# A change to a kernel

A Trainium2 kernel in raw Bass. Each change is traced through the code before it is run; then its result is given, and at the end why.

## The inputs

From the reference program:

~~~python
kernel_name = 'mk_xattn_seq_d2_seqx_r4_9b0c7c'
~~~

The reference program's inputs, by name, type and shape:

~~~text
x: float32 [16, 256, 256]
ctx_1024: float32 [16, 77, 256]
mask_BxS_ff1: float32 [16, 256]
L0_xattn_sa_wq: float32 [256, 256]
L0_xattn_sa_wk: float32 [256, 256]
L0_xattn_sa_wv: float32 [256, 256]
L0_xattn_sa_wo: float32 [256, 256]
L0_xattn_ca_wq: float32 [256, 256]
L0_xattn_ca_wk: float32 [256, 256]
L0_xattn_ca_wv: float32 [256, 256]
L0_xattn_ca_wo: float32 [256, 256]
L0_xattn_ff_w1: float32 [1024, 256]
L0_xattn_ff_b1: float32 [1024]
L0_xattn_ff_w2: float32 [256, 1024]
L0_xattn_ff_b2: float32 [256]
L0_xattn_ln1_g: float32 [256]
L0_xattn_ln1_b: float32 [256]
L0_xattn_ln2_g: float32 [256]
L0_xattn_ln2_b: float32 [256]
L0_xattn_ln3_g: float32 [256]
L0_xattn_ln3_b: float32 [256]
L1_xattn_Wq: float32 [256, 256]
L1_xattn_bq: float32 [256]
L1_xattn_Wk: float32 [256, 256]
L1_xattn_bk: float32 [256]
L1_xattn_Wv: float32 [256, 256]
L1_xattn_bv: float32 [256]
L1_xattn_Wg: float32 [512, 256]
L1_xattn_bg: float32 [256]
~~~

## The kernel

This version passes the check below. Parts that the changes do not touch are left out, as marked.

~~~python
from contextlib import ExitStack
import concourse.bass as bass
from concourse import mybir
F32 = mybir.dt.float32
F32R = mybir.dt.float32r
BF16 = mybir.dt.bfloat16
I32 = mybir.dt.int32
ACT = mybir.ActivationFunctionType
ALU = mybir.AluOpType
AX = mybir.AxisListType
P = 128
B = 16
S = 256
SC = 77
D = 256
H = 16
DH = D // H
F = 1024
KT = D // P
# ... lines 20 to 22 left out
CT = B * SC
G = 4
SCALE = 1.0 / 16.0
MASK = -1e10
EPS = 1e-6
TINY = 1e-30
ROOT_BITS, ROOT_SLOPE, ROOT_SHIFT = float(0x5F1FFFF9), -0.703952253, 2.38924456 * 0.703952253
# ... lines 30 to 35 stand in the diff
def f32(ap):
    return ap.bitcast(F32)
def atleast(eng, s, v):
    if not (isinstance(v, int) and v <= 0):
        eng.wait_ge(s, v)
class Sems:
    def __init__(self, nc):
        self.nc, self.held, self.n = nc, [], 0
    def stage(self, fn, *args, **kw):
        made = fn(self.nc, *args, **kw)
# ... lines 46 to 49 left out
    def __call__(self, name):
        self.n += 1
        self.held.append(self.nc.alloc_semaphore(f"{name}_{self.n}"))
        return self.held[-1]
def placed(nc, ctx, t, name, shape, ty):
    t.place[name] = -(-nc.sbuf_base // 32) * 32
    return ctx.enter_context(nc.sbuf_tensor(name, shape, ty))
def mm3(pe, out, a, b, kts, start=True, stop=True):
    last = None
    seq = [(kt, x, y) for kt in kts for x, y in ((0, 0), (1, 0), (0, 1))]
# ... lines 60 to 65 stand in the diff
    A = lambda n: a["L0_xattn_" + n]
    NC = len(CCH)
    NTOK = (CT + P - 1) // P
# ... lines 69 to 75 stand in the diff
    cwk = [sb(f"cwk{i}", [P, KT, D], F32R) for i in range(2)]
    cwv = [sb(f"cwv{i}", [P, KT, D], F32R) for i in range(2)]
    wvv = [sb(f"wvv{i}", [P, KT, 2 * D], F32R) for i in range(2)]
    wkq = [sb(f"wkq{i}", [P, KT, D], F32R) for i in range(2)]
    wqg = sb("wqg", [P, 2, KT, D], F32R)
    parts = sb("parts", [P, 3, B, KT, SC], BF16)
    rest = [sb(f"rest{i}", [P, 512], F32) for i in range(2)]
    fold = sb("fold", [P, B, 2, KT, SCE], F32R)
    at = lambda n, s, ty, place: nc.alloc_sbuf_tensor_at("x_" + n, s, ty, offset=t.place[place])
    vs = [at(f"vs{i}", [P, H, 2 * DH], F32, place) for i, place in enumerate(("raw_ca_wq", "raw_ca_wo"))]
    vv = [at(f"vv{i}", [P, 2, 2 * D], F32R, place) for i, place in enumerate(("ca_wq0", "ca_wo0"))]
    const_zeroed, const_made = sem("const_zeroed"), sem("const_made")
    colv = sb("colv", [P, 4], F32)
# ... lines 89 to 95 stand in the diff
    small, c_loaded = sem("x_small"), [sem("x_ctx") for _ in range(NC)]
    names = ("pads", "ones", "ch", "cl", "wh", "wl", "k", "kp1", "kr", "kp2", "kp3", "wkq", "wkqh", "wkql", "a", "ah", "al", "w2", "w2h", "w2l", "wqg",
             "wqgh", "wqgl", "vec", "colv", "rowa", "rowb", "rowh", "rowl", "cb", "cbf", "cbh", "cbl", "vv", "vvh", "vvl", "vs", "vsc")
    (s_pads, s_ones, s_ch, s_cl, s_wh, s_wl, s_k, s_kp1, s_kr, s_kp2, s_kp3, s_wkq, s_wkqh, s_wkql, s_a, s_ah, s_al, s_w2, s_w2h, s_w2l, s_wqg,
     s_wqgh, s_wqgl, s_vec, s_colv, s_rowa, s_rowb, s_rowh, s_rowl, s_cb, s_cbf, s_cbh, s_cbl, s_vv, s_vvh, s_vvl, s_vs,
# ... lines 101 to 108 stand in the diff
    byb = lambda v, c0, cn: v[:, c0:c0 + cn].rearrange("p (b s) -> p b s", s=SC)
    with nc.Block() as block:
        @block.sync
        def _(sp):
            src = a["ctxT"].rearrange("(k p) c -> p k c", p=P)
            for i, (c0, cn) in enumerate(CCH):
                sp.dma_start(cf[:, :, c0:c0 + cn], src[:, :, c0:c0 + cn]).then_inc(c_loaded[i], 16)
# ... lines 116 to 118 left out
            for i in range(2):
                sp.dma_start(t.x[i][:], a["xT"][i].rearrange("(k p) s -> p k s", p=P)).then_inc(t.x_loaded[i], 16)
            for n, v in t.rows.items():
                sp.dma_start(v[:], A(n).partition_broadcast(P)).then_inc(small, 16)
# ... lines 123 to 131 stand in the diff
            for i in range(NTOK):
                r = rows_of(i)
# ... lines 134 to 141 left out
            sp.wait_ge(small, 16 * (len(t.rows) + len(t.cols) + 1 + 2))
        @block.tensor
        def _(pe):
            mt = nc.tensor.matmul
# ... lines 146 to 153 left out
            pe.wait_ge(w_loaded["wkT"], 16)
            pe.wait_ge(w_loaded["wqT"], 16)
            square(0, "wkT", "wqT").then_inc(s_wkq, 1)
            for n in range(KT * NC):
                ot, c = divmod(n, NC)
                c0, cn = CCH[c]
                if n == 0:
                    pe.wait_ge(s_wl, 1)
# ... lines 162 to 166 left out
            pe.wait_ge(w_loaded["wvT"], 16)
            pe.wait_ge(w_loaded["wg2"], 16)
            square(1, "wvT", "wg2").then_inc(s_w2, 1)
            pe.wait_ge(small, 16 * (len(t.rows) + len(t.cols) + 1 + 2))
            bq, bk, bv = t.cols["bq"], t.cols["bk"], t.cols["bv"]
            for ot in range(KT):
                plain(vec[:, ot:ot + 1], lambda kt: raw["wqT"][:, kt, ot * P:(ot + 1) * P], lambda kt: bk[:, kt:kt + 1])
                plain(vec[:, 2 + ot:3 + ot], lambda kt: raw["wkT"][:, kt, ot * P:(ot + 1) * P], lambda kt: bq[:, kt:kt + 1])
            plain(vec[0:1, 4:5], lambda kt: bq[:, kt:kt + 1], lambda kt: bk[:, kt:kt + 1])
# ... lines 176 to 185 stand in the diff
                mm3(nc.tensor, kps[n % 2][:, 0:cn], lambda x, kt: wkq[x][:, kt, ot * P:(ot + 1) * P],
                    lambda y, kt: (ch, cl)[y][:, kt, c0:c0 + cn], range(KT)).then_inc(s_a, 1)
            pe.wait_ge(s_colv, 1)
            for c, (c0, cn) in enumerate(CCH):
                if c < 2:
                    pe.wait_ge(s_al, KT * NC - 1 + c)
                atleast(pe, s_cbf, c - 1)
# ... lines 193 to 199 stand in the diff
                atleast(pe, s_vvl, i - 1)
                mm3(nc.tensor, tps[i % 2][0:r, :], lambda x, kt: (ch, cl)[x][:, kt, tok], lambda y, kt: wvv[y][:, kt, :], range(KT)).then_inc(s_vv, 1)
                atleast(pe, s_vsc, i)
                mm3(nc.tensor, vps[0:r, 0:D], lambda x, kt: (ch, cl)[x][:, kt, tok], lambda y, kt: cwv[y][:, kt, :],
                    range(KT)).then_inc(s_vs, 1)
        @block.scalar
        def _(act):
            for n, w in (("wkT", a["WkT"]), ("wqT", a["WqT"]), ("cwk", A("ca_wk")), ("wvT", a["WvT"]), ("wg2", a["L1_xattn_Wg"][D:2 * D, :])):
                act.dma_start(raw[n], lay(w)).then_inc(w_loaded[n], 16)
            act.dma_start(bgr[:], a["L1_xattn_bg"].unsqueeze(0)).then_inc(small, 16)
            act.dma_start(bvr[:], a["L1_xattn_bv"].unsqueeze(0)).then_inc(small, 16)
            def weight_high(i):
# ... lines 212 to 217 stand in the diff
                nc.scalar.activation(ch[:, :, c0:c0 + cn], cf[:, :, c0:c0 + cn], ACT.Copy).then_inc(s_ch, 1)
            for n in range(KT * NC):
                ot, c = divmod(n, NC)
                c0, cn = CCH[c]
                act.wait_ge(s_k, n + 1)
# ... lines 223 to 234 stand in the diff
                c0, cn = CCH[c]
# ... lines 236 to 243 stand in the diff
            act.wait_ge(s_rowb, 1)
            nc.scalar.activation(row[:, 0, :], rowf[:], ACT.Copy).then_inc(s_rowh, 1)
            act.wait_ge(s_wqg, 1)
            nc.scalar.activation(wqg[:, 0, :, :], two(fps[0]), ACT.Copy).then_inc(s_wqgh, 1)
            for i in range(NTOK):
                r = rows_of(i)
# ... lines 250 to 260 stand in the diff
            def weight_low(i):
                n, hi, lo, s = split[i]
                dve.wait_ge(s_wh, i + 1)
                nc.vector.scalar_tensor_tensor(lo, raw[n], s, f32(hi), ALU.mult, ALU.subtract).then_inc(s_wl, 1)
            weight_low(0)
            for c, (c0, cn) in enumerate(CCH):
                dve.wait_ge(s_ch, c + 1)
                nc.vector.tensor_tensor(cl[:, :, c0:c0 + cn], cf[:, :, c0:c0 + cn], f32(ch[:, :, c0:c0 + cn]), ALU.subtract).then_inc(s_cl, 1)
            for n in range(KT * NC):
                ot, c = divmod(n, NC)
                c0, cn = CCH[c]
                dve.wait_ge(s_kp1, n + 1)
# ... lines 273 to 278 stand in the diff
            nc.vector.tensor_scalar(colv[:, 0:2], vec[:, 0:2], SCALE, None, ALU.mult)
            nc.vector.tensor_scalar(cb0[:], vec[0:1, 4:5], 1.0, None, ALU.mult)
            nc.vector.tensor_scalar(colv[:, 2:4], vec[:, 2:4], 1.0, None, ALU.mult).then_inc(s_colv, 1)
            nc.vector.tensor_copy(rowf[:, 0:D], bvr[:])
# ... lines 283 to 296 stand in the diff
            for c, (c0, cn) in enumerate(CCH):
                dve.wait_ge(s_cbh, c + 1)
                nc.vector.tensor_tensor(cb[:, c0 // SC:(c0 + cn) // SC, 1, 0:SC], byb(cbf, c0, cn), f32(cb[:, c0 // SC:(c0 + cn) // SC, 0, 0:SC]),
                                        ALU.subtract).then_inc(s_cbl, 1)
            dve.wait_ge(s_rowh, 1)
            nc.vector.tensor_tensor(row[:, 1, :], rowf[:], f32(row[:, 0, :]), ALU.subtract).then_inc(s_rowl, 1)
            dve.wait_ge(s_wqgh, 1)
            nc.vector.tensor_tensor(wqg[:, 1, :, :], two(fps[0]), f32(wqg[:, 0, :, :]), ALU.subtract).then_inc(s_wqgl, 1)
            dve.wait_ge(s_ones, 2)
            for i in range(NTOK):
                r = rows_of(i)
                dve.wait_ge(s_vvh, i + 1)
                nc.vector.tensor_tensor(vv[i % 2][0:r, 1, :], tps[i % 2][0:r, :], f32(vv[i % 2][0:r, 0, :]), ALU.subtract).then_inc(s_vvl, 1)
# ... lines 310 to 323 stand in the diff
            pool.wait_ge(const_zeroed, 3)
            for m in (t.ident, t.identb):
# ... lines 326 to 329 left out
            for n in range(KT * NC):
                ot, c = divmod(n, NC)
                c0, cn = CCH[c]
# ... lines 333 to 358 stand in the diff
    pT = [sb(f"pT{i}", [P, 512], F32) for i in range(NPT)]
    tr = [sb(f"tr{i}", [P, 512], F32) for i in range(2)]
    rc = [sb(f"rc{i}", [P, 16], F32) for i in range(2)]
    on = [sb(f"on{i}", [P, 8, 2, DH], F32) for i in range(2)]
# ... lines 363 to 410 left out
    cb = [gat(f"cb{i}", [1, 2, SCE], F32R, "a_xh0", i * row_bytes) for i in range(ND)]
# ... lines 412 to 417 left out
    turned_rows = lambda c: bank1 if c < LONE_H else bank0
    xo = lambda c: pair[0] if c < LONE_XO else pair[(c - LONE_XO + 1) % 2]
# ... lines 420 to 432 stand in the diff
    c_shifted = [sem("c_shift_rows") for _ in range(2)]
    c_wh, c_wl = sem("c_weight_high"), sem("c_weight_low")
    names = ("z", "zr", "h", "ht", "xh", "xl", "q", "p1", "r1", "p2", "p3", "score", "max", "mt", "mh", "ml", "scoreT", "exp",
             "av", "tr", "rc", "on", "nt", "oh", "ol", "y", "res", "stat", "agg", "dev", "z2", "z2r", "h2", "ht2",
             "kept", "fxh", "fxl", "up", "hh", "hid", "hl", "down", "fres", "fstat", "fagg", "rest_dev", "fdev")
    (c_z, c_zr, c_h, c_ht, c_xh, c_xl, c_q, c_p1, c_r1, c_p2, c_p3, c_s, c_max, c_mt, c_mh, c_ml, c_st, c_exp, c_av, c_tr,
     c_rc, c_on, c_nt, c_oh, c_ol, c_y, c_res, c_stat, c_agg, c_dev, c_z2, c_z2r, c_h2, c_ht2,
     c_kept, c_fxh, c_fxl, c_up, c_hh, c_hid, c_hl, c_down, c_fres, c_fstat, c_fagg, c_rest_dev, c_fdev) = (sem("c_" + n) for n in names)
    g_wqg, g_row = sem("g_weights"), sem("g_row")
    g_fold, g_value = [sem("g_fold") for _ in range(ND)], [sem("g_values") for _ in range(ND)]
    stored = [sem("out_stored") for _ in range(2)]
    names = ("nmr", "half", "onef", "one", "pad", "z", "zg", "h", "ht", "xh", "xl", "sc", "max", "exp", "rec", "p", "pt", "pth", "ptl",
             "gates", "xo", "fact", "gated", "fin")
    (g_nmr, g_half, g_onef, g_one, g_pad, g_z, g_zg, g_h, g_ht, g_xh, g_xl, g_sc, g_max, g_exp, g_rec, g_p, g_pt, g_pth, g_ptl,
     g_gates, g_xo, g_fact, g_gated, g_fin) = (sem("g_" + n) for n in names)
    real = lambda b: 0 <= b < B
    two = lambda v: v[:].rearrange("p (k s) -> p k s", k=KT)
# ... lines 450 to 488 left out
    with nc.Block() as block:
        @block.sync
        def _(sp):
            def load_x(c):
                atleast(sp, s_xl, c - 1)
                sp.dma_start(x[c % 2][:], xT_dram[c].rearrange("(k p) s -> p k s", p=P)).then_inc(x_loaded[c % 2], 16)
            def load_stacks(c):
                sp.wait_ge(s_p3, c + 1)
# ... lines 497 to 510 stand in the diff
                atleast(sp, c_st, V * (c - NSTK + 1))
                row = 0
                for n in (3, 2, 1):
                    for term in range(n):
                        sp.dma_start(skx[c % NSTK][row + term:row + n * DH:n].rearrange("r h s -> r (h s)"),
                                     d.kc[:, term, c].rearrange("(d e) x -> d e x", d=DH)).then_inc(c_stacked[c % NSTK], 16)
                    row += n * DH
            def load_values(c):
                if c < NSTK:
                    sp.wait_ge(s_av, 4 * (B - NSTK + c + 1))
                atleast(sp, c_av, 4 * (c - NSTK + 1))
                sp.dma_start(vc[c % NSTK].rearrange("p h c -> p (h c)"), d.vc[c * SC:(c + 1) * SC]).then_inc(c_stacked[c % NSTK], 16)
            def load_feed_weights(i):
                rows = slice(i * P, (i + 1) * P) if i < KT else slice((i - KT) * 4 * P, (i - KT + 1) * 4 * P)
                src = (w1_dram if i < KT else w2_dram)[rows].rearrange("(k p) c -> p k c", p=P)
                sp.dma_start(raw_w[i][:].rearrange("p a b -> p (a b)").rearrange("p (k c) -> p k c", k=src.shape[1]), src).then_inc(c_loaded[i], 16)
            def load_queries(c):
                sp.wait_ge(c_p3, c + 1)
                row = 0
                for term, n in ((0, 3), (1, 2), (2, 1)):
                    for i in range(n):
# ... lines 532 to 542 stand in the diff
                        for w, src in t.next_weights:
                            sp.dma_start(w[:], src).then_inc(raw_loaded, 16)
                    sp.dma_start(t.res[:, QT * (n + 2):QT * (n + 2) + QT, :], x_dram[n + 2]).then_inc(res_loaded[n % 2], 16)
# ... lines 546 to 555 left out
            def load_gated(c):
# ... lines 557 to 562 left out
                sp.dma_start(f32(cb[c % ND][:].rearrange("o x s -> o (x s)")), d.cb[:, c * 2 * SCE:(c + 1) * 2 * SCE]).then_inc(g_fold[c % ND], 16)
                if c >= ND:
                    sp.wait_ge(g_xo, c - ND + 1)
                sp.dma_start(f32(gvv[c % ND][0:SC].rearrange("p x c -> p (x c)")), d.vv[c * SC:(c + 1) * SC]).then_inc(g_value[c % ND], 16)
# ... lines 567 to 569 left out
            for c in range(ND):
                load_gated(c)
                sp.dma_start(f32(gvv[c][SC:SCE].rearrange("p x c -> p (x c)")), d.row).then_inc(g_row, 16)
# ... lines 573 to 580 left out
        def _(pe):
            mt = nc.tensor.matmul
            def scores(g):
# ... lines 584 to 596 left out
                last.then_inc(s_s, 1)
            def turn_max(c):
                if not real(c):
                    return
                pe.wait_ge(s_max, U * (c + 1))
                pe.wait_ge(s_vev, min(c + 3, B))
                atleast(pe, c_xl, c - (B - 3))
                nc.tensor.transpose(bank0[:, 0:P], nm[c % 2][:], t.ident[:]).then_inc(s_mt, 1)
            def scores_turned(g):
# ... lines 606 to 618 left out
                last.then_inc(s_st, 1)
            def values(rr):
# ... lines 621 to 624 left out
                if rr == 0:
                    pe.wait_ge(v_ones, NVP)
                pe.wait_ge(s_sel, 3 * rr + 3)
                if r == 0:
                    pe.wait_ge(s_vev, c + 1)
# ... lines 630 to 632 left out
                for i in range(4):
                    mt(avps[j][32 * i:32 * i + 32, col:col + S], vpad[c % NVP][:, 0, 4 * r + i, :],
                       pT[(3 * rr + i // 2) % NPT][:, i % 2 * S:i % 2 * S + S], start=True, stop=False, skip_group_check=True)
                for i in range(4):
                    last = mt(avps[j][32 * i:32 * i + 32, col + P:col + S], vpad[c % NVP][:, 1, 4 * r + i, :],
# ... lines 638 to 644 stand in the diff
                    atleast(pe, s_vev, c)
                    atleast(pe, s_ml, c - 2)
                    atleast(pe, s_res, c - 5)
                w, ot = divmod(i, 2)
                last = mm3(nc.tensor, misc[:, i * S:(i + 1) * S], lambda a, kt: (wq, wk)[w][a][:, kt, ot * P:(ot + 1) * P],
                           lambda a, kt: (xh, xl)[a][c % 2][:, kt, :], range(KT))
                if i == 3:
                    last.then_inc(s_qk, 1)
            def project_v(c, kt_):
                if not real(c):
# ... lines 655 to 660 stand in the diff
                    last.then_inc(s_v, 1)
            def project_out(c, qt):
                if not real(c):
                    return
                if qt == 0:
                    pe.wait_ge(s_ol, c + 1)
                    pe.wait_ge(s_r1, min(c + 6, B))
# ... lines 668 to 689 left out
            def turn_h(c):
# ... lines 691 to 693 left out
                if c == 0:
                    pe.wait_ge(s_vev, B)
                pe.wait_ge(s_ml, min(B - 2 + c, B))
# ... lines 697 to 833 left out
            def gated_turn_h(c):
# ... lines 835 to 837 left out
                rows = turned_rows(c)
# ... lines 839 to 925 left out
        def _(act):
            def x_high(c):
                if not real(c):
                    return
                atleast(act, x_loaded[c % 2], 16 * (c // 2))
# ... lines 931 to 937 stand in the diff
                    act.wait_ge(stacked[(c - 2) % NSTK], 16 * 12 * ((c - 2) // NSTK + 1))
                nc.scalar.activation(parts[c % 2][:, :, 0, :, :], misc[:].rearrange("p (w k s) -> p w k s", w=2, k=KT),
                                     ACT.Copy).then_inc(s_p1, 1)
            def spread_v(c):
                if not real(c):
                    return
                act.wait_ge(s_v, c + 1)
                atleast(act, s_av, 4 * (c - NVP + 1))
                nc.scalar.activation(vpad[c % NVP][:, :, :, 0:DH], bank0.rearrange("p (k h d) -> p k h d", k=QT, d=DH),
                                     ACT.Copy).then_inc(s_vev, 1)
            def shift_high(c):
                if not real(c):
                    return
                act.wait_ge(s_mt, c + 1)
                atleast(act, shifted[c % 2], 16 * (c // 2))
                nc.scalar.activation(mT[c % 2][0:2 * H], bank0[0:2 * H, 0:P], ACT.Copy).then_inc(s_mh, 1)
            def shift_rows(c):
                if not real(c):
                    return
                act.wait_ge(s_ml, c + 1)
                act.dma_start(sq[c % NSTK][KS:KX].rearrange("r h s -> r (h s)"), mT[c % 2][:]).then_inc(shifted[c % 2], 16)
            def exps(g):
                if not real(g // U):
                    return
                act.wait_ge(s_st, g + 1)
                atleast(act, s_av, (g - NPT) // 3 + 1)
                nc.scalar.activation(pT[g % NPT][:], stps[g % 2][:], ACT.Exp).then_inc(s_exp, 1)
            def o_high(c):
# ... lines 966 to 968 left out
                atleast(act, s_y, c)
                nc.scalar.activation(oh[:], o[c % 2][:], ACT.Copy).then_inc(s_oh, 1)
# ... lines 971 to 978 stand in the diff
                if s == 3:
                    shift_rows(n - 1)
# ... lines 981 to 991 left out
            def centred_scale(c, z, done, before, rstd):
# ... lines 993 to 997 left out
                last.then_inc(done, 1)
            def cross_x_high(c):
# ... lines 1000 to 1002 left out
                if c == 0:
                    act.wait_ge(s_v, B - 1)
                atleast(act, c_q, c)
                nc.scalar.activation(cxh[:], two(hy), ACT.Copy).then_inc(c_xh, 1)
            def fx_high(c):
# ... lines 1008 to 1010 left out
                if c == 0:
                    act.wait_ge(s_v, B)
                    act.wait_ge(s_av, 4 * B)
                atleast(act, c_up, FT * (c - 1))
                nc.scalar.activation(fxh[c % 2][:], two(hy), ACT.Copy).then_inc(c_fxh, 1)
            def cross_part_one(c):
# ... lines 1017 to 1019 left out
                if c < 2:
                    act.wait_ge(stacked[(c + 2) % NSTK], 16 * 12 * (B // NSTK))
# ... lines 1022 to 1058 left out
            def weight_high(i):
                src, w, hi, lo = pieces[i]
                act.wait_ge(c_loaded[w], 16)
                if i == 0:
                    act.wait_ge(s_v, B)
                if i == 2 * KT:
                    act.wait_ge(s_av, 4 * B)
                nc.scalar.activation(hi, src, ACT.Copy).then_inc(c_wh, 1)
# ... lines 1067 to 1128 left out
            def p_high(c):
# ... lines 1130 to 1133 left out
                nc.scalar.activation(pth[:], pt[0:SCE, 0:S].rearrange("p (q s) -> p q s", q=QT), ACT.Copy).then_inc(g_pth, 1)
# ... lines 1135 to 1159 left out
        def _(dve):
            def maxes(g):
# ... lines 1162 to 1165 left out
                dve.wait_ge(s_s, g + 1)
                if u == 0:
                    atleast(dve, s_mt, c - 1)
                nc.vector.tensor_reduce(nm[c % 2][:, QT * heads[0] + qt:QT * heads[-1] + qt + 1:QT],
                                        sps[g % 2][:].rearrange("p (h k) -> p h k", h=len(heads)),
                                        AX.X, ALU.max, negate=True).then_inc(s_max, 1)
            def shift_low(c):
                if not real(c):
                    return
# ... lines 1175 to 1181 stand in the diff
                nc.vector.tensor_tensor(rest[:].rearrange("p (w k) s -> p w k s", w=2),
                                        misc[:].rearrange("p (w k s) -> p w k s", w=2, k=KT),
                                        parts[c % 2][:, :, 0, :, :], ALU.subtract).then_inc(s_r1, 1)
            def turn_av(c, j):
                if not real(c):
                    return
                dve.wait_ge(s_av, 4 * c + 2 * j + 2)
                atleast(dve, s_on, 2 * (c - 1) + j + 1)
                nc.vector.transpose(tr[j][:], avps[j][:]).then_inc(s_tr, 1)
                dve.wait_ge(s_tr, 2 * c + j + 1)
                nc.vector.reciprocal(rc[j][:], tr[j][:].rearrange("p (a r) -> p a r", r=32)[:, :, DH]).then_inc(s_rc, 1)
# ... lines 1193 to 1206 left out
            def moments(c, qt):
# ... lines 1208 to 1212 left out
                nc.vector.bn_stats(stat[:], t.res[:, n, :]).then_inc(s_stat, 1)
# ... lines 1214 to 1219 left out
            def next_weight_low(i):
                dve.wait_ge(s_wh, i + 1)
                nc.vector.scalar_tensor_tensor(t.next_split[i][1][:], t.next_weights[i][0][:], t.next_scale[i], f32(t.next_split[i][0][:]),
                                               ALU.mult, ALU.subtract).then_inc(s_wl, 1)
# ... lines 1224 to 1274 left out
            def weight_low(i):
                src, w, hi, lo = pieces[i]
                dve.wait_ge(c_wh, i + 1)
                if i == 0:
                    dve.wait_ge(s_wl, 2)
                if i == 2 * KT:
                    dve.wait_ge(s_p3, B)
                    dve.wait_ge(stacked[2], 16 * 12 * (B // NSTK))
                    dve.wait_ge(stacked[3], 16 * 12 * (B // NSTK))
                    dve.wait_ge(s_on, 2 * B)
                nc.vector.tensor_tensor(lo, src, f32(hi), ALU.subtract).then_inc(c_wl, 1)
# ... lines 1286 to 1487 left out
            def gated_constants():
# ... lines 1489 to 1491 left out
                for v in p_sb:
                    nc.vector.memset(v[:, :, SC:SCE], 1.0).then_inc(g_pad, 1)
# ... lines 1494 to 1517 left out
        def _(pool):
            def x_low(c):
                if not real(c):
                    return
                pool.wait_ge(s_xh, c + 1)
# ... lines 1523 to 1534 stand in the diff
                                        parts[c % 2][:, :, 1, :, :], ALU.subtract).then_inc(s_p3, 1)
            def causal(g):
                c, u = divmod(g, U)
# ... lines 1538 to 1540 left out
                pool.wait_ge(s_exp, g + 1)
                v = pT[g % NPT][:].rearrange("p (h q) -> p h q", h=len(heads))[:, :, 0:P]
                nc.gpsimd.affine_select(out=v, in_=v, compare_op=ALU.is_ge, fill=0.0, base=0,
                                        pattern=[[0, len(heads)], [1, P]], channel_multiplier=-1).then_inc(s_sel, 1)
            def scale(c, j):
                if not real(c):
                    return
                pool.wait_ge(s_rc, 2 * c + j + 1)
                atleast(pool, s_nt, 2 * (c - 1) + j + 1)
                nc.gpsimd.tensor_tensor(on[j][:], tr[j][:].rearrange("p (o q r) -> p q o r", o=2, r=32)[:, :, :, 0:DH],
                                        rc[j][:].rearrange("p (o q) -> p q o", o=2).unsqueeze(3).broadcast_to([P, 8, 2, DH]),
                                        ALU.mult).then_inc(s_on, 1)
            def o_low(c):
                if not real(c):
                    return
# ... lines 1556 to 1563 stand in the diff
                    scale(n - 3, 1)
                    if n >= 0:
                        x_low(n + 2)
                if n == -1 and 3 <= s < 3 + NVP:
                    nc.gpsimd.memset(vpad[s - 3][:, :, :, DH:2 * DH], 1.0).then_inc(v_ones, 1)
# ... lines 1569 to 1594 left out
            def cross_part_three(c):
# ... lines 1596 to 1598 left out
                nc.gpsimd.tensor_tensor(cparts[c % 2][:, 2, :, :], crest[:], cparts[c % 2][:, 1, :, :], ALU.subtract).then_inc(c_p3, 1)
# ... lines 1600 to 1695 left out
def program(nc, a, out):
    with ExitStack() as whole:
        sem = Sems(nc)
        run = sem.stage
        t, d = Tensors(), Tensors()
        t.place = {}
        def sb(name, shape, dt, ctx=whole):
            return placed(nc, ctx, t, name, shape, dt)
        t.ident = sb("ident", [P, P], F32)
        t.res = sb("res", [P, NT, D], F32)
        t.mv, t.rstd = sb("mv", [P, NT, 2], F32), sb("rstd", [P, NT], F32)
        t.stats = [sb(n, [P, NT], F32) for n in ("var", "root", "prod", "dev")]
        t.rows = {n: sb(n, [P, D], F32) for n in ("ln1_g", "ln1_b", "ln2_g", "ln2_b", "ln3_g", "ln3_b", "ff_b2")}
        t.cols = {n: sb(n + "_col", [P, k], F32) for n, k in (("ff_b1", FT), ("bq", KT), ("bk", KT), ("bv", KT))}
        t.mask = sb("mask", [P, NT], F32)
        rows = t.rows
# ... lines 1712 to 1716 left out
        d.row = nc.dram_tensor("bias_row", (1, 4 * D), F32).ap()
        d.cb = nc.dram_tensor("key_bias", (1, B * 2 * SCE), F32).ap()
        A = lambda n: a["L0_xattn_" + n]
        with ExitStack() as mid:
            t.next_split = [[sb(f"{n}{i}", [P, KT, D], F32R, mid) for i in range(2)] for n in ("ca_wq", "ca_wo")]
            t.next_scale = (SCALE, 1.0)
            with ExitStack() as ctx:
                t.identb, t.maskb = sb("identb", [P, P], BF16, ctx), sb("maskb", [P, G, P], BF16, ctx)
                sw = [[sb(f"{n}{i}", [P, KT, D], F32R, ctx) for i in range(2)] for n in ("swq", "swk", "swv", "swo")]
                t.x = [sb(f"x{i}", [P, KT, S], F32, ctx) for i in range(2)]
                t.vv_stored = [whole.enter_context(nc.semaphore(f"vv_stored_{i}")) for i in range(2)]
                t.vs_stored = [whole.enter_context(nc.semaphore(f"v_stored_{i}")) for i in range(2)]
# ... lines 1729 to 1734 stand in the diff
                    t.cols["ff_b1"], rows["ff_b2"], (rows["ln1_g"][:], rows["ln1_b"][:]), (rows["ln2_g"][:], rows["ln2_b"][:]),
                    (rows["ln3_g"][:], rows["ln3_b"][:]), d, A("ff_w1"), A("ff_w2"), out.rearrange("b (q p) d -> b p q d", p=P))
# ... lines 1737 to 1765 left out
~~~

## The check

Each version is built for the chip and then run in the instruction-level simulator with its race detector on. The run must end, and the outputs must be finite and agree with the reference within bounds. A version can fail by a data race, a semaphore race, a deadlock, NaN or inf, wrong values, a read of memory that it has not written, or a refusal by the build. The simulator fills memory that was never written with NaN and refuses most reads of bytes that still belong to an earlier tile.

## Change 1, to the kernel above

~~~diff
--- before.py
+++ after.py
@@ -30,6 +30,8 @@
 TERMS = [(0, 0), (0, 1), (0, 2), (1, 0), (1, 1), (2, 0)]
 NTERM = len(TERMS)
 KS = NTERM * DH
+KX = KS + 2
+NSTK, EARLY = 4, 2
 CB = 6
 CCH = [(c * SC, min(CB, B - c) * SC) for c in range(0, B, CB)]
 SCE = SC + 1
@@ -60,6 +62,22 @@
     for n, (kt, x, y) in enumerate(seq):
         last = pe.matmul(out, a(x, kt), b(y, kt), start=start and n == 0, stop=stop and n == len(seq) - 1)
     return last
+def causal_head(nc, ctx, t):
+    sb = lambda n, s, ty: placed(nc, ctx, t, "a_" + n, s, ty)
+    t.xh = [sb(f"xh{i}", [P, KT, S], F32R) for i in range(2)]
+    t.xl = [sb(f"xl{i}", [P, KT, S], F32R) for i in range(2)]
+    t.parts = [sb(f"parts{i}", [P, 2, 3, KT, S], BF16) for i in range(2)]
+    t.rest = sb("rest", [P, 2 * KT, S], F32)
+    t.first_stack = [sb(n, [KX, H, S], BF16) for n in ("sq0", "sk0")]
+    made = lambda n: ctx.enter_context(nc.semaphore("a_" + n))
+    t.stacked = [made(f"stacked{i}") for i in range(NSTK)]
+    t.s_xh, t.s_xl, t.s_qk, t.s_p1, t.s_r1, t.s_p2, t.s_p3 = (made(n) for n in ("xh", "xl", "qk", "p1", "r1", "p2", "p3"))
+def stack_rows():
+    row = 0
+    for term, n in ((0, 3), (1, 2), (2, 1)):
+        for i in range(n):
+            yield slice(row + i, row + n * DH, n), term, i
+        row += n * DH
 def context_products(nc, ctx, sem, t, a, sw, d):
     sb = lambda n, s, ty: ctx.enter_context(nc.sbuf_tensor("x_" + n, s, ty))
     ps = lambda n: ctx.enter_context(nc.psum_tensor("x_" + n, [P, 512], F32))
@@ -69,7 +87,7 @@
     rows_of = lambda i: min(P, CT - i * P)
     flat = t.res[:].rearrange("p n c -> p (n c)")
     spare = lambda at, c: flat[:, at:at + KT * c].rearrange("p (k c) -> p k c", k=KT)
-    names = ("cwk", "cwv", "wkT", "wqT", "wvT", "wv", "wg1", "wg2", "swq", "swk", "swv", "swo")
+    names = ("cwk", "wkT", "wvT", "wg2", "cwv", "wv", "wqT", "wg1", "swq", "swk", "swv", "swo")
     raw = {n: spare(KT * CT + KT * D * i, D) if i < 11 else sb("raw_" + n, [P, KT, D], F32)[:] for i, n in enumerate(names)}
     cf = spare(0, CT)
     ch, cl = sb("ctx_high", [P, KT, CT], F32R), sb("ctx_low", [P, KT, CT], F32R)
@@ -89,7 +107,8 @@
     bgr, bvr = sb("bgr", [1, D], F32), sb("bvr", [1, D], F32)
     rowf, row = sb("rowf", [1, 2 * D], F32), sb("row", [1, 2, 2 * D], F32R)
     cb0 = sb("cb0", [1, 1], F32)
-    cbf, cb = sb("cbf", [1, CT], F32), sb("cb", [1, B, 2, SCE], F32R)
+    at_res = lambda n, s, ty, words: nc.alloc_sbuf_tensor_at("x_" + n, s, ty, offset=t.place["res"] + 4 * words)
+    cbf, cb = at_res("cbf", [1, CT], F32, KT * CT + KT * D), at_res("cb", [1, B, 2, SCE], F32R, 0)
     kps, tps, fps = [ps(f"k{i}") for i in range(2)], [ps(f"t{i}") for i in range(2)], [ps(f"f{i}") for i in range(2)]
     vps, vec = ps("v"), ps("vec")
     w_loaded = {n: sem("xw_" + n) for n in raw}
@@ -101,8 +120,8 @@
      s_vsc) = (sem("x_" + n) for n in names)
     k_stored, a_stored, g_stored, row_stored, cb_stored = (sem("x_stored_" + n) for n in ("k", "a", "g", "row", "cb"))
     vv_stored, vs_stored = t.vv_stored, t.vs_stored
-    split = [("cwk", cwk[0][:], cwk[1][:], 1.0), ("cwv", cwv[0][:], cwv[1][:], 1.0), ("wv", wvv[0][:, :, 0:D], wvv[1][:, :, 0:D], 1.0),
-             ("swq", sw[0][0][:], sw[0][1][:], SCALE), ("swk", sw[1][0][:], sw[1][1][:], 1.0), ("swv", sw[2][0][:], sw[2][1][:], 1.0),
+    split = [("cwk", cwk[0][:], cwk[1][:], 1.0), ("swq", sw[0][0][:], sw[0][1][:], SCALE), ("swk", sw[1][0][:], sw[1][1][:], 1.0),
+             ("cwv", cwv[0][:], cwv[1][:], 1.0), ("wv", wvv[0][:, :, 0:D], wvv[1][:, :, 0:D], 1.0), ("swv", sw[2][0][:], sw[2][1][:], 1.0),
              ("swo", sw[3][0][:], sw[3][1][:], 1.0)]
     lay = lambda w: w.rearrange("(k p) c -> p k c", p=P)
     two = lambda v: v[:].rearrange("p (k s) -> p k s", k=KT)
@@ -123,9 +142,16 @@
             for n, v in t.cols.items():
                 sp.dma_start(v[:], a[n + "_col"]).then_inc(small, 16)
             sp.dma_start(t.mask[:], a["maskT"]).then_inc(small, 16)
+            sp.wait_ge(t.s_p3, 1)
+            for rows, term, i in stack_rows():
+                sp.dma_start(t.first_stack[0][rows].rearrange("r h s -> r (h s)"),
+                             t.parts[0][:, 0, term].rearrange("p k s -> p (k s)")).then_inc(t.stacked[0], 16)
+                sp.dma_start(t.first_stack[1][rows].rearrange("r h s -> r (h s)"),
+                             t.parts[0][:, 1, i].rearrange("p k s -> p (k s)")).then_inc(t.stacked[0], 16)
             sp.wait_ge(s_rowl, 1)
             sp.dma_start(d.row, f32(row[:].rearrange("o x c -> o (x c)"))).then_inc(row_stored, 16)
             sp.wait_ge(s_cbl, NC)
+            sp.wait_ge(s_pads, 2)
             sp.dma_start(d.cb, f32(cb[:].rearrange("o b x s -> o (b x s)"))).then_inc(cb_stored, 16)
             sp.wait_ge(s_wqgl, 1)
             sp.dma_start(d.wqg, f32(wqg[:].rearrange("p x k c -> p (x k c)"))).then_inc(g_stored, 16)
@@ -176,10 +202,22 @@
             pe.wait_ge(w_loaded["wg1"], 16)
             plain(vec[0:1, D:2 * D], lambda kt: bv[:, kt:kt + 1], lambda kt: raw["wg2"][:, kt, :], stop=False)
             plain(vec[0:1, D:2 * D], lambda kt: bq[:, kt:kt + 1], lambda kt: raw["wg1"][:, kt, :], start=False).then_inc(s_vec, 1)
+            def project_qk(c):
+                pe.wait_ge(t.s_xl, c + 1)
+                atleast(pe, t.s_r1, c)
+                for i in range(2 * KT):
+                    w, ot = divmod(i, KT)
+                    last = mm3(nc.tensor, tps[w][:, ot * S:(ot + 1) * S], lambda x, kt: sw[w][x][:, kt, ot * P:(ot + 1) * P],
+                               lambda y, kt: (t.xh, t.xl)[y][c][:, kt, :], range(KT))
+                last.then_inc(t.s_qk, 1)
+            pe.wait_ge(s_wl, 3)
+            project_qk(0)
             pe.wait_ge(s_wkql, 1)
             for n in range(KT * NC):
                 ot, c = divmod(n, NC)
                 c0, cn = CCH[c]
+                if n == NC:
+                    project_qk(1)
                 if n < 2:
                     pe.wait_ge(s_kr, KT * NC - 1 + n)
                 atleast(pe, s_al, n - 1)
@@ -193,7 +231,8 @@
                 plain(kps[c % 2][0:1, 0:cn], lambda kt: colv[:, 2 + kt:3 + kt], lambda kt: cf[:, kt, c0:c0 + cn]).then_inc(s_cb, 1)
             square(0, "wqT", "wg1").then_inc(s_wqg, 1)
             pe.wait_ge(s_w2l, 1)
-            pe.wait_ge(s_wl, 3)
+            pe.wait_ge(s_wl, 5)
+            pe.wait_ge(t.s_r1, EARLY)
             for i in range(NTOK):
                 r = rows_of(i)
                 tok = slice(i * P, i * P + r)
@@ -212,6 +251,14 @@
                 n, hi, lo, s = split[i]
                 act.wait_ge(w_loaded[n], 16)
                 nc.scalar.activation(hi, raw[n], ACT.Copy, scale=s).then_inc(s_wh, 1)
+            def x_high(c):
+                act.wait_ge(t.x_loaded[c], 16)
+                nc.scalar.activation(t.xh[c][:], t.x[c][:], ACT.Copy).then_inc(t.s_xh, 1)
+            def part_one(c):
+                act.wait_ge(t.s_qk, c + 1)
+                for w in range(2):
+                    last = nc.scalar.activation(t.parts[c][:, w, 0, :, :], two(tps[w]), ACT.Copy)
+                last.then_inc(t.s_p1, 1)
             weight_high(0)
             for c, (c0, cn) in enumerate(CCH):
                 act.wait_ge(c_loaded[c], 16)
@@ -223,12 +270,18 @@
                 nc.scalar.activation(parts[:, 0, c0 // SC:(c0 + cn) // SC, ot, :], byb(kps[n % 2], 0, cn), ACT.Copy).then_inc(s_kp1, 1)
                 act.wait_ge(s_kr, n + 1)
                 nc.scalar.activation(parts[:, 1, c0 // SC:(c0 + cn) // SC, ot, :], byb(rest[n % 2], 0, cn), ACT.Copy).then_inc(s_kp2, 1)
+                if n in (2, 3):
+                    weight_high(n - 1)
+                if n == 4:
+                    x_high(0)
             act.wait_ge(s_wkq, 1)
             nc.scalar.activation(wkq[0][:], two(fps[0]), ACT.Copy, scale=SCALE).then_inc(s_wkqh, 1)
             act.wait_ge(s_w2, 1)
             nc.scalar.activation(wvv[0][:, :, D:2 * D], two(fps[1]), ACT.Copy).then_inc(s_w2h, 1)
-            weight_high(1)
-            weight_high(2)
+            x_high(1)
+            weight_high(3)
+            weight_high(4)
+            part_one(0)
             act.wait_ge(s_colv, 1)
             for n in range(KT * NC):
                 ot, c = divmod(n, NC)
@@ -236,8 +289,11 @@
                 act.wait_ge(s_a, n + 1)
                 nc.scalar.activation(fold[:, c0 // SC:(c0 + cn) // SC, 0, ot, 0:SC], byb(kps[n % 2], 0, cn), ACT.Identity,
                                      bias=colv[:, ot:ot + 1]).then_inc(s_ah, 1)
+                if n == NC:
+                    part_one(1)
             act.wait_ge(s_kp3, KT * NC)
             act.dma_start(d.kc.rearrange("p t b x -> p (t b x)"), parts[:].rearrange("p t b k s -> p (t b k s)")).then_inc(k_stored, 16)
+            act.wait_ge(s_cb, NC)
             for c, (c0, cn) in enumerate(CCH):
                 act.wait_ge(s_cbf, c + 1)
                 nc.scalar.activation(cb[:, c0 // SC:(c0 + cn) // SC, 0, 0:SC], byb(cbf, c0, cn), ACT.Copy).then_inc(s_cbh, 1)
@@ -250,11 +306,11 @@
                 act.wait_ge(s_vv, i + 1)
                 atleast(act, vv_stored[i % 2], 16 * (i // 2))
                 nc.scalar.activation(vv[i % 2][0:r, 0, :], tps[i % 2][0:r, :], ACT.Copy).then_inc(s_vvh, 1)
-                if 3 + i < len(split):
-                    weight_high(3 + i)
+                if 5 + i < len(split):
+                    weight_high(5 + i)
                 if i == 1:
                     act.wait_ge(s_al, KT * NC)
-                    act.wait_ge(s_pads, 2)
+                    act.wait_ge(s_pads, 1)
                     act.dma_start(d.fold.rearrange("p b x -> p (b x)"), f32(fold[:].rearrange("p b x k s -> p (b x k s)"))).then_inc(a_stored, 16)
         @block.vector
         def _(dve):
@@ -273,6 +329,8 @@
                 atleast(dve, s_kp3, n - 1)
                 nc.vector.tensor_tensor(byb(rest[n % 2], 0, cn), byb(kps[n % 2], 0, cn), parts[:, 0, c0 // SC:(c0 + cn) // SC, ot, :],
                                         ALU.subtract).then_inc(s_kr, 1)
+                if n in (3, 4):
+                    weight_low(n - 2)
             dve.wait_ge(s_wkqh, 1)
             nc.vector.scalar_tensor_tensor(wkq[1][:], two(fps[0]), SCALE, f32(wkq[0][:]), ALU.mult, ALU.subtract).then_inc(s_wkql, 1)
             dve.wait_ge(s_vec, 1)
@@ -283,14 +341,23 @@
             nc.vector.tensor_tensor(rowf[:, D:2 * D], vec[0:1, D:2 * D], bgr[:], ALU.add).then_inc(s_rowb, 1)
             dve.wait_ge(s_w2h, 1)
             nc.vector.tensor_tensor(wvv[1][:, :, D:2 * D], two(fps[1]), f32(wvv[0][:, :, D:2 * D]), ALU.subtract).then_inc(s_w2l, 1)
-            weight_low(1)
-            weight_low(2)
+            weight_low(3)
+            weight_low(4)
+            def remainder(c):
+                dve.wait_ge(t.s_p1, c + 1)
+                atleast(dve, t.s_p3, c)
+                for w in range(2):
+                    last = nc.vector.tensor_tensor(t.rest[:, w * KT:(w + 1) * KT, :], two(tps[w]), t.parts[c][:, w, 0, :, :], ALU.subtract)
+                last.then_inc(t.s_r1, 1)
+            remainder(0)
             for n in range(KT * NC):
                 ot, c = divmod(n, NC)
                 c0, cn = CCH[c]
                 dve.wait_ge(s_ah, n + 1)
                 nc.vector.scalar_tensor_tensor(fold[:, c0 // SC:(c0 + cn) // SC, 1, ot, 0:SC], byb(kps[n % 2], 0, cn), colv[:, ot:ot + 1],
                                                f32(fold[:, c0 // SC:(c0 + cn) // SC, 0, ot, 0:SC]), ALU.add, ALU.subtract).then_inc(s_al, 1)
+                if n == NC:
+                    remainder(1)
             for c, (c0, cn) in enumerate(CCH):
                 dve.wait_ge(s_cb, c + 1)
                 nc.vector.tensor_scalar(cbf[:, c0:c0 + cn], kps[c % 2][0:1, 0:cn], cb0[:], SCALE, ALU.add, ALU.mult).then_inc(s_cbf, 1)
@@ -310,14 +377,13 @@
                 dve.wait_ge(s_vs, i + 1)
                 atleast(dve, vs_stored[i % 2], 16 * (i // 2))
                 nc.vector.tensor_copy(vs[i % 2][0:r, :, 0:DH], vps[0:r, 0:D].rearrange("p (h d) -> p h d", d=DH)).then_inc(s_vsc, 1)
-                if 3 + i < len(split):
-                    weight_low(3 + i)
+                if 5 + i < len(split):
+                    weight_low(5 + i)
         @block.gpsimd
         def _(pool):
             for v in vs:
                 nc.gpsimd.memset(v[:, :, DH:2 * DH], 1.0).then_inc(s_ones, 1)
             nc.gpsimd.memset(f32(fold[:, :, :, :, SC:SCE]), 0.0).then_inc(s_pads, 1)
-            nc.gpsimd.memset(f32(cb[:, :, :, SC:SCE]), 0.0).then_inc(s_pads, 1)
             nc.gpsimd.memset(t.ident[:], 0.0).then_inc(const_zeroed, 1)
             nc.gpsimd.memset(t.identb[:], 0.0).then_inc(const_zeroed, 1)
             nc.gpsimd.memset(t.maskb[:], 0.0).then_inc(const_zeroed, 1)
@@ -333,26 +399,39 @@
                 pool.wait_ge(s_kp2, n + 1)
                 nc.gpsimd.tensor_tensor(parts[:, 2, c0 // SC:(c0 + cn) // SC, ot, :], byb(rest[n % 2], 0, cn),
                                         parts[:, 1, c0 // SC:(c0 + cn) // SC, ot, :], ALU.subtract).then_inc(s_kp3, 1)
+            def x_low(c):
+                pool.wait_ge(t.s_xh, c + 1)
+                nc.gpsimd.tensor_tensor(t.xl[c][:], t.x[c][:], f32(t.xh[c][:]), ALU.subtract).then_inc(t.s_xl, 1)
+            def part_two(c):
+                pool.wait_ge(t.s_r1, c + 1)
+                nc.gpsimd.tensor_copy(t.parts[c][:, :, 1, :, :], t.rest[:].rearrange("p (w k) s -> p w k s", w=2)).then_inc(t.s_p2, 1)
+            def part_three(c):
+                pool.wait_ge(t.s_p2, c + 1)
+                nc.gpsimd.tensor_tensor(t.parts[c][:, :, 2, :, :], t.rest[:].rearrange("p (w k) s -> p w k s", w=2),
+                                        t.parts[c][:, :, 1, :, :], ALU.subtract).then_inc(t.s_p3, 1)
+            x_low(0)
+            x_low(1)
+            part_two(0)
+            part_three(0)
+            part_two(1)
+            part_three(1)
+            pool.wait_ge(s_cb, NC)
+            nc.gpsimd.memset(f32(cb[:, :, :, SC:SCE]), 0.0).then_inc(s_pads, 1)
 def causal_cross_feed_gated(nc, ctx, sem, t, wq, wk, wv, wo, x_dram, xT_dram, b1, b2, ln1, ln2, ln3, d, w1_dram, w2_dram, out):
     sb = lambda n, s, ty: placed(nc, ctx, t, "a_" + n, s, ty)
     ps = lambda n, c: ctx.enter_context(nc.psum_tensor("a_" + n, [P, c], F32))
-    KX = KS + 2
     PAIR_OF_ONES = 1.0 + 0x3F80 / 2.0 ** 23
     U, V, VS = 12, 8, 6
     NU = U * B
-    NSTK, NPT, NVP, NPX, NHID = 4, 6, 4, 4, 3
+    NPT, NVP, NPX, NHID = 6, 4, 4, 3
     ST_LAG, EXP_LAG, SEL_LAG, AV_LAG = 20, 21, 22, 25
     CST_LAG, CAV_LAG, UP_LAG = 11, 13, 44
     groups = [range(0, 6), range(6, 11), range(11, 16)]
     CAUSAL, CROSS, GATED = 0, 1, 2
     ND, GV, LONE_H, LONE_XO = 3, 4, 9, 11
     x = t.x
-    xh = [sb(f"xh{i}", [P, KT, S], F32R) for i in range(2)]
-    xl = [sb(f"xl{i}", [P, KT, S], F32R) for i in range(2)]
-    parts = [sb(f"parts{i}", [P, 2, 3, KT, S], BF16) for i in range(2)]
-    rest = sb("rest", [P, 2 * KT, S], F32)
-    sq = [sb(f"sq{i}", [KX, H, S], BF16) for i in range(NSTK)]
-    sk = [sb(f"sk{i}", [KX, H, S], BF16) for i in range(NSTK)]
+    xh, xl, parts, rest = t.xh, t.xl, t.parts, t.rest
+    sq, sk = ([first] + [sb(f"{n}{i}", [KX, H, S], BF16) for i in range(1, NSTK)] for first, n in zip(t.first_stack, ("sq", "sk")))
     vpad = [sb(f"vpad{i}", [P, QT, H, 2 * DH], F32) for i in range(NVP)]
     nm = [sb(f"nm{i}", [P, P], F32) for i in range(2)]
     mT = [sb(f"mT{i}", [64, P], BF16) for i in range(2)]
@@ -420,13 +499,14 @@
     stacks_dead = lambda eng, i: eng.wait_ge(c_st, V * (B - NSTK + i + 1))
     x_loaded = [sem("x_loaded") for _ in range(2)]
     res_loaded = [sem("res_loaded") for _ in range(2)]
-    stacked = [sem("stacked") for _ in range(NSTK)]
+    stacked = t.stacked
     shifted = [sem("shift_rows") for _ in range(2)]
     raw_loaded = sem("a_next_weights")
     nm_made, sk_ones, v_ones = sem("a_max_zeroed"), sem("a_stack_ones"), sem("a_value_ones")
-    names = ("xh", "xl", "qk", "p1", "r1", "p2", "p3", "v", "vev", "score", "max", "mt", "mh", "ml", "scoreT", "exp", "sel",
+    s_xh, s_xl, s_qk, s_p1, s_r1, s_p2, s_p3 = t.s_xh, t.s_xl, t.s_qk, t.s_p1, t.s_r1, t.s_p2, t.s_p3
+    names = ("v", "vev", "score", "max", "mt", "mh", "ml", "scoreT", "exp", "sel",
              "av", "tr", "rc", "on", "nt", "oh", "ol", "y", "res", "stat", "agg", "wh", "wl", "root")
-    (s_xh, s_xl, s_qk, s_p1, s_r1, s_p2, s_p3, s_v, s_vev, s_s, s_max, s_mt, s_mh, s_ml, s_st, s_exp, s_sel, s_av, s_tr, s_rc,
+    (s_v, s_vev, s_s, s_max, s_mt, s_mh, s_ml, s_st, s_exp, s_sel, s_av, s_tr, s_rc,
      s_on, s_nt, s_oh, s_ol, s_y, s_res, s_stat, s_agg, s_wh, s_wl, s_root) = (sem("a_" + n) for n in names)
     c_loaded = [sem("feed_weights") for _ in range(4)]
     c_stacked = [sem("c_stacked") for _ in range(NSTK)]
@@ -497,14 +577,10 @@
                 atleast(sp, s_st, U * (c - NSTK + 1))
                 q, k, done = sq[c % NSTK], sk[c % NSTK], stacked[c % NSTK]
                 src = parts[c % 2]
-                row = 0
-                for term, n in ((0, 3), (1, 2), (2, 1)):
-                    for i in range(n):
-                        sp.dma_start(q[row + i:row + n * DH:n].rearrange("r h s -> r (h s)"),
-                                     src[:, 0, term].rearrange("p k s -> p (k s)")).then_inc(done, 16)
-                        sp.dma_start(k[row + i:row + n * DH:n].rearrange("r h s -> r (h s)"),
-                                     src[:, 1, i].rearrange("p k s -> p (k s)")).then_inc(done, 16)
-                    row += n * DH
+                for rows, term, i in stack_rows():
+                    sp.dma_start(q[rows].rearrange("r h s -> r (h s)"), src[:, 0, term].rearrange("p k s -> p (k s)")).then_inc(done, 16)
+                    if c >= EARLY:
+                        sp.dma_start(k[rows].rearrange("r h s -> r (h s)"), src[:, 1, i].rearrange("p k s -> p (k s)")).then_inc(done, 16)
             def load_keys(c):
                 if c < NSTK:
                     sp.wait_ge(s_st, U * (B - NSTK + c + 1))
@@ -532,11 +608,13 @@
                         sp.dma_start(sq[c % NSTK][row + i:row + n * DH:n].rearrange("r h s -> r (h s)"),
                                      cparts[c % 2][:, term].rearrange("p k s -> p (k s)")).then_inc(c_stacked[c % NSTK], 16)
                     row += n * DH
+            load_stacks(1)
             for n in range(-2, B):
                 if real(n + 4):
                     load_x(n + 4)
                 if real(n + 2):
-                    load_stacks(n + 2)
+                    if n + 2 >= EARLY:
+                        load_stacks(n + 2)
                     if n == 4:
                         for v in (*t.vv_stored, *t.vs_stored):
                             sp.wait_ge(v, 16 * (t.value_tiles // 2))
@@ -638,7 +716,7 @@
                               pT[(3 * rr + 2) % NPT][:, i * P:(i + 1) * P], start=False, stop=True, skip_group_check=True)
                 last.then_inc(s_av, 1)
             def project_qk(c, i):
-                if not real(c):
+                if not real(c) or c < EARLY:
                     return
                 if i == 0:
                     pe.wait_ge(s_xl, c + 1)
@@ -655,6 +733,8 @@
                     return
                 if kt_ == 0:
                     pe.wait_ge(s_r1, c + 1)
+                    if c < EARLY:
+                        atleast(pe, s_vev, c)
                 last = mm3(nc.tensor, bank0[:, kt_ * D:(kt_ + 1) * D], lambda a, kt: (xh, xl)[a][c % 2][:, kt, kt_ * P:(kt_ + 1) * P],
                            lambda a, kt: wv[a][:, kt, :], range(KT))
                 if kt_ == 1:
@@ -931,7 +1011,7 @@
                 atleast(act, s_v, c - 1)
                 nc.scalar.activation(xh[c % 2][:], x[c % 2][:], ACT.Copy).then_inc(s_xh, 1)
             def part_one(c):
-                if not real(c):
+                if not real(c) or c < EARLY:
                     return
                 act.wait_ge(s_qk, c + 1)
                 if c >= 2:
@@ -971,8 +1051,9 @@
             def next_weight_high(i):
                 act.wait_ge(raw_loaded, 16 * 2)
                 nc.scalar.activation(t.next_split[i][0][:], t.next_weights[i][0][:], ACT.Copy, scale=t.next_scale[i]).then_inc(s_wh, 1)
-            x_high(0)
-            x_high(1)
+            act.wait_ge(s_p3, EARLY)
+            for rows, _, i in stack_rows():
+                act.dma_start(sk[1][rows].rearrange("r h s -> r (h s)"), parts[1][:, 1, i].rearrange("p k s -> p (k s)")).then_inc(stacked[1], 16)
             def causal_slot(n, s):
                 if s == 2:
                     shift_high(n - 1)
@@ -1175,7 +1256,7 @@
                 dve.wait_ge(s_mh, c + 1)
                 nc.vector.tensor_tensor(mT[c % 2][2 * H:4 * H], bank0[0:2 * H, 0:P], mT[c % 2][0:2 * H], ALU.subtract).then_inc(s_ml, 1)
             def remainder(c):
-                if not real(c):
+                if not real(c) or c < EARLY:
                     return
                 dve.wait_ge(s_p1, c + 1)
                 atleast(dve, s_p3, c)
@@ -1523,12 +1604,12 @@
                 atleast(pool, s_v, c - 1)
                 nc.gpsimd.tensor_tensor(xl[c % 2][:], x[c % 2][:], f32(xh[c % 2][:]), ALU.subtract).then_inc(s_xl, 1)
             def part_two(c):
-                if not real(c):
+                if not real(c) or c < EARLY:
                     return
                 pool.wait_ge(s_r1, c + 1)
                 nc.gpsimd.tensor_copy(parts[c % 2][:, :, 1, :, :], rest[:].rearrange("p (w k) s -> p w k s", w=2)).then_inc(s_p2, 1)
             def part_three(c):
-                if not real(c):
+                if not real(c) or c < EARLY:
                     return
                 pool.wait_ge(s_p2, c + 1)
                 nc.gpsimd.tensor_tensor(parts[c % 2][:, :, 2, :, :], rest[:].rearrange("p (w k) s -> p w k s", w=2),
@@ -1556,8 +1637,6 @@
                 pool.wait_ge(s_oh, c + 1)
                 atleast(pool, s_y, c)
                 nc.gpsimd.tensor_tensor(ol[:], o[c % 2][:], f32(oh[:]), ALU.subtract).then_inc(s_ol, 1)
-            x_low(0)
-            x_low(1)
             def causal_slot(n, s):
                 causal(U * n + s - SEL_LAG)
                 if s == 0:
@@ -1729,6 +1808,7 @@
                 t.value_tiles = -(-CT // P)
                 t.x_loaded = [whole.enter_context(nc.semaphore(f"x_first_{i}")) for i in range(2)]
                 t.next_weights = [(sb("raw_" + n, [P, KT, D], F32, ctx), A(n).rearrange("(k p) c -> p k c", p=P)) for n in ("ca_wq", "ca_wo")]
+                causal_head(nc, ctx, t)
                 with ExitStack() as st:
                     run(context_products, st, sem, t, a, sw, d)
                 run(causal_cross_feed_gated, ctx, sem, t, *sw, a["x"].rearrange("b (q p) d -> b p q d", p=P), a["xT"],
~~~

### Trace

**1. The hunks, in order.**
- Constants: KX = 98, NSTK and EARLY become global.
- `causal_head`: xh, xl, parts, rest, sq0, sk0, four `stacked` semaphores and seven others are made before the context stage. `stack_rows` yields six row sets.
- `names`: the raw slots inside `res` are permuted. `cbf` and `cb` move into `res`.
- `split` is reordered.
- SP: fills stack 0 and waits for `s_pads` 2.
- PE: `project_qk(0/1)` on tps; waits s_wl 3, s_wl 5, s_r1 2.
- ACT: x_high, part_one, moved weight_high calls, a wait for `s_cb`, and `s_pads` reduced to 1.
- DVE: remainder and moved weight_low calls. Pool: x_low, part_two, part_three, and the cb memset moved last.
- Stage two: shared names, guards `c < EARLY`, `load_stacks(1)`, sk[1] DMAs on ACT, and a `s_vev` wait in `project_v`.

**2. Space.** The context stage grows, so it is summed per partition.
- Whole: 512 + 32768 + 256 + 128 + 512 + 7168 + 128 + 128 = 41600 (FT = 8).
- next_split 8192; identb and maskb 1280; sw 16384; x 4096; raw_ca 4096: 75648.
- Head: xh and xl 8192, parts 12288, rest 4096, stacks 16384: 116608.
- Context: raw_swo 2048, ch/cl 19712, cwk 4096, cwv 4096, wvv 8192, wkq 4096, wqg 4096, parts 14784, rest 4096, fold 19968, colv 32, bgr/bvr 2048, rowf 2048, row 4096, cb0 32 = 93440.
- Total 210048, against about 208 KiB usable by the Trainium skill's SBUF page. It fits by about 2,800 bytes. Lines 1712 to 1716 are left out; they sit beside DRAM declarations.

**3. Do cb and cbf destroy live data in `res`?** cf is words 0..2463. Slots of 512 follow: cwk 2464, wkT 2976, wvT 3488, wg2 4000, cwv 4512. `cb` holds 16·2·78 = 2496 words, so it covers cf and 32 words of cwk. `cbf` covers 2976..4207: wkT, wvT and part of wg2.
- wkT, wvT and wg2 are read on PE by the squares and the vec products, all before `s_vec`. DVE waits for `s_vec`, then for `s_cb` c+1, before writing cbf. A write for c = 0 while PE still reads cf for c = 1 touches separate words.
- The later `square(0, "wqT", "wg1")` reads slots 6 and 7, from word 5536: disjoint.
- cf's last PE readers are the cb products. ACT and Pool both wait for `s_cb` NC = 3 before touching cb. DVE's cb write waits for s_cbh.
- cwk's raw words are last read by weight_low(0), and PE waited for s_wl 1 long before s_cb.

**4. cb against its store and the res loads.** SP waits for s_cbl 3 and s_pads 2 before the store, so both the rows and the pads are written. Stage two then loads `res` over cb. The wait on `cb_stored` is not among the printed lines (134 to 141 are left out). That semaphore belongs to the first stage alone, so its only possible wait lies there.

**5. Does `s_pads` 1 still mean fold?** The fold memset is the first increment. The cb memset comes much later on Pool, after `s_cb` 3. Value 1 can only be fold.

**6. First products, deadlock.** KT·NC = 6.
- ACT issues weight_high(1) at n=2, weight_high(2) at n=3 and x_high(0) at n=4. DVE issues weight_low(1) at n=3 and weight_low(2) at n=4, each after the matching s_wh can arrive.
- Pool ends its six kp3 steps, then runs x_low(0) and x_low(1); x_high(1) follows w2h, which needs only early PE work.
- PE passes s_vec, s_wl 3 and s_xl 1, then does project_qk(0). ACT part_one(0) gets s_qk 1; DVE remainder(0) gets s_p1 1; s_wh 4 and 5 precede it.
- PE at n=3 needs s_r1 1 and s_xl 2: both available. ACT after n=3 needs s_qk 2, already issued. DVE after n=3 needs s_p1 2 and s_p3 1. PE n=5 needs s_al 4, given by DVE n=3 before remainder(1).
- The cb loop: PE c=0,1 need s_al 5,6; c=2 needs cbf 1, which needs only s_cb 1. ACT's s_cb 3 wait holds nothing PE needs there. No cycle.

**7. PSUM and operands.** The two groups in tps[w] run in sequence, so the second start cannot cut an open sum. project_qk(1) waits for s_r1 1, after ACT and DVE reads of both banks. The value loop waits for s_r1 2. DVE takes one PSUM input; Pool takes only SBUF. `two(tps[w])` is [P,2,256], matching `parts[c][:, w, 0]`.

**8. rest and parts.** remainder(1) waits for s_p3 1, after Pool's last read of rest. part_three waits for s_p2, covering Pool after Pool. Single increments sit on the last of two in-order instructions.

**9. Are the stacks complete?** Stack 0: six yields times two DMAs = 192 on stacked[0]. Each moves 16 rows of 4096, equal to 128·512. Stack 1: six q DMAs on SP from `load_stacks(1)` and six k DMAs on ACT, also 192. ACT waits for s_p3 2. Reuse for c=5 waits for s_st 24, after PE used stack 1. The ones rows 96..97 are outside rows 0..95. part_one(2) and part_one(3) wait for stacked[0] and stacked[1] at 192, which protects parts.

**10. Removed waits in stage two.** For c = 0,1 project_qk held s_xl and s_vev c. s_xl was met in stage one; `atleast(pe, s_vev, c)` in project_v restores the bank0 protection. s_ml and s_res were nonpositive. load_x(2) waits for s_xl 1, already true and meaning x[0] is consumed. x_high(2) and x_low(2) wait for s_v 1, after both readers of xh[0]. x_high's `x_loaded` is a second-stage semaphore counting from zero: c=2 waits for 16, as loaded. misc at c=2 is untouched before; c=3 has s_vev 3, which follows s_r1 3.

**11. Addresses in stage two.** The order becomes sq0, sk0, sq1.., sk1... Aliases by `t.place` keep their names; any that span two stacks would be in left-out lines 363 to 410.

**12. Weight order.** s_wl 5 covers cwv and wv before the value products; swv and swo follow at i = 0 and 1. project_qk(0) at s_wl 3 covers swq and swk.

**13. Weighing.** No printed line shows a fault. The riskiest access is cb over cf, closed by `act.wait_ge(s_cb, NC)` and Pool's equal wait. What remains is the narrow space and left-out aliases. The forecast is a pass.

Verdict before the run: it passes the check (chance of passing: 82 in 100).

### Result

The version passed the check. It also gave the right result on a Trainium2 chip.

## Why change 1 passed

A near version failed with a data race:

~~~text
PsumBankConflict: PSUM bank conflict (core 0): Activation READ(a_misc) and the earlier PE WRITE(a_misc) both use PSUM bank 6, partitions 0-31, and nothing orders them: the earlier instruction is PE instruction #296 and engine Activation is only synchronized with PE instructions through #284.
Prior Instruction I-1525 :  PE Matmult out=[dt.float32@a_misc_set+256:[[1024, 128], [1, 256]]] in=[dt.float32r@swv1_set+256:[[512, 128], [1, 256]], dt.float32r@a_xh1_set+384:[[512, 128], [1, 128]]] start_tensor_calc=False stop_tensor_calc=True tile_size=(128, 128) tile_position=(0, 0)  update:S[a_v_72]++1
[cut]
~~~

From that version to this one:

~~~diff
--- before.py
+++ after.py
@@ -734,4 +734,6 @@
                 if kt_ == 0:
                     pe.wait_ge(s_r1, c + 1)
+                    if c < EARLY:
+                        atleast(pe, s_vev, c)
                 last = mm3(nc.tensor, bank0[:, kt_ * D:(kt_ + 1) * D], lambda a, kt: (xh, xl)[a][c % 2][:, kt, kt_ * P:(kt_ + 1) * P],
                            lambda a, kt: wv[a][:, kt, :], range(KT))
~~~

The place most easily broken is the bank shared by value projection and scratch. Before the change, `project_qk(1, 0)` waited `atleast(pe, s_vev, c)`, so PE held until ACT's `spread_v(0)` had read `bank0`. The new guard `if not real(c) or c < EARLY: return` skips that call for c = 0 and 1, and its wait goes with it.

The near version lacked only the two lines in `project_v`. Its message shows it: PE #296, a `swv1` by `a_xh1` matmul updating `a_v`, is the last matmul of `project_v(1, 1)`. A `project_v` has 2 × 6 = 12 matmuls, and 296 − 12 = 284 is the last PE instruction ACT was synchronised with, likely through `act.wait_ge(s_v, c + 1)` at c = 0. The ACT reader is therefore likely `spread_v(0)`; the message does not name its line.

With `atleast(pe, s_vev, c)` at c = 1, PE waits for s_vev 1. At c = 0 nothing is needed. From c = 2 on, `project_qk` keeps the wait.

The deciding rule, from the Trainium skill's PSUM page and the message, is that two engines' accesses to one bank and quadrant must be ordered. The skill says the chip raises `PSUM_COLLISION` on overlap. The near version on a chip: not run. This version was right there.

The trace in hindsight. The forecast was right. Step 10 decided it: it lists the wait lost with `project_qk` and names `atleast(pe, s_vev, c)` in `project_v` as its replacement.

One claim in it is false: "misc at c=2 is untouched before". The message labels the `project_v(1)` output `a_misc`, so `bank0` lies in `misc` and was already written. What protects c = 2 is `atleast(pe, s_vev, c)`, value 2, in `project_qk`.

Step 4's `cb_stored` wait and step 11's aliases rest on left-out lines, and "its only possible wait lies there" is a guess, since other lines are left out too. Step 2's space sum recounts to 210048; the build accepted the kernel. The pass shows the checker found no fault in either the store or the aliases.

To carry over. When a guard makes early iterations skip a PE function, list every wait that function held and check which later PE write to the same PSUM bank relied on it.
